# A change to a kernel

A Trainium2 kernel in raw Bass. Each change is traced through the code before it is run; then its result is given, and at the end why.

## The inputs

The reference program's inputs, by name, type and shape:

~~~text
x: float32 [32, 128, 256]
ctx_1024: float32 [32, 128, 256]
mask_BxSxS2_ff1: float32 [32, 128, 128]
L0_xattn_Wq: float32 [256, 256]
L0_xattn_bq: float32 [256]
L0_xattn_Wk: float32 [256, 256]
L0_xattn_bk: float32 [256]
L0_xattn_Wv: float32 [256, 256]
L0_xattn_bv: float32 [256]
L0_ffn_w1: float32 [1024, 256]
L0_ffn_b1: float32 [1024]
L0_ffn_w2: float32 [256, 1024]
L0_ffn_b2: float32 [256]
L1_xattn_Wq: float32 [256, 256]
L1_xattn_bq: float32 [256]
L1_xattn_Wk: float32 [256, 256]
L1_xattn_bk: float32 [256]
L1_xattn_Wv: float32 [256, 256]
L1_xattn_bv: float32 [256]
L1_xattn_Wo: float32 [256, 256]
L1_xattn_bo: float32 [256]
L1_ffn_router_w: float32 [8, 256]
L1_ffn_router_b: float32 [8]
L1_ffn_experts_inter: float32 [8, 256, 1024]
L1_ffn_experts_out: float32 [8, 1024, 256]
~~~

## The kernel

This version passes the check below. Parts that the changes do not touch are left out, as marked.

~~~python
from contextlib import ExitStack
import concourse.bass as bass
from concourse import mybir
F32 = mybir.dt.float32
F32R = mybir.dt.float32r
BF16 = mybir.dt.bfloat16
I32 = mybir.dt.int32
ALU = mybir.AluOpType
ACT = mybir.ActivationFunctionType
AX = mybir.AxisListType
P = 128
D = 256
KC = D // P
NH = 16
HD = D // NH
NI = 1024
IC = NI // P
NE = 8
B = 32
GB = 4
NG = B // GB
GT = GB * P
UH = 8
NU = GB * NH // UH
NT = 6
SR = NT * HD
EPS = 1e-5
MASKED = 10000.0
# ... lines 29 to 34 stand in the diff
WQ, WK, WV, WO = (0, 3), (1, 4), (2, 5), 6
def build(nc, x, ctxT, mask, wT, bq, bk, bv, bo, w1, w1T, b1, w2T, b2, rwT, rb, e1, e2, out):
# ... lines 37 to 44 left out
    with ctx:
        def sb(name, shape, dt=F32):
            return ctx.enter_context(nc.sbuf_tensor(name, shape, dt))
        def sem(name):
            return ctx.enter_context(nc.semaphore(name))
        w_hi = sb("w_hi", [P, 7, KC, D], F32R)
        w_lo = sb("w_lo", [P, 7, KC, D], F32R)
# ... lines 52 to 57 left out
        bv_sb = sb("bv_sb", [P, 2, D])
# ... lines 59 to 67 left out
        ones = sb("ones", [P, P])
        half = sb("half", [P, GB])
# ... lines 70 to 75 stand in the diff
        stats = sb("stats", [P, GB, 6])
        mv = sb("mv", [P, GB, 2])
# ... lines 78 to 81 left out
        xm_hi = sb("xm_hi", [P, KC, GT], F32R)
        xm_lo = sb("xm_lo", [P, KC, GT], F32R)
        c_raw = sb("c_raw", [P, KC, GT])
        c_hi = sb("c_hi", [P, KC, GT], F32R)
        c_lo = sb("c_lo", [P, KC, GT], F32R)
        pf = sb("pf", [P, KC, GT])
        parts = sb("parts", [P, 3, KC, GT], BF16)
        v_sb = sb("v_sb", [P, 2, GB, NH, HD + 1])
# ... lines 90 to 105 left out
        h_hi = sb("h_hi", [P, 3, GT], F32R)
        h_lo = sb("h_lo", [P, 3, GT], F32R)
        ew_raw = sb("ew_raw", [P, RING, 2 * D])
        ew_hi = sb("ew_hi", [P, RING, 2 * D], F32R)
        ew_lo = sb("ew_lo", [P, RING, 2 * D], F32R)
# ... lines 111 to 119 left out
        ps = ctx.enter_context(nc.psum_tensor("ps", [P, 8, 512], F32))
# ... lines 121 to 123 left out
        s_wload = [sem("s_wload_a"), sem("s_wload_b")]
# ... lines 125 to 127 left out
        s_whi = sem("s_weights_hi")
# ... lines 129 to 136 left out
        s_chi = sem("s_ctx_hi")
        s_clo = sem("s_ctx_lo")
        s_kvmm = sem("s_kv_products")
        s_vev = sem("s_v_evacuated")
        s_qmm = sem("s_q_products")
        s_pev = sem("s_projection_evacuated")
        s_ph = sem("s_part0")
# ... lines 144 to 146 left out
        s_scr = sem("s_parts_in_dram")
# ... lines 148 to 163 left out
        s_exp = sem("s_exp")
        s_pv = sem("s_pv")
# ... lines 166 to 184 left out
        s_fy = sem("s_ffn_scaled")
# ... lines 186 to 191 left out
        s_x3 = sem("s_x3")
# ... lines 193 to 199 left out
        s_ewhi = sem("s_expert_chunk_hi")
        s_ewlo = sem("s_expert_chunk_lo")
        s_m1 = sem("s_moe_up")
        s_mhhi = sem("s_moe_h_hi")
        s_mhlo = sem("s_moe_h_lo")
        s_m2 = sem("s_moe_down")
# ... lines 206 to 231 left out
        def count(value):
            return max(value, 0) if isinstance(value, int) else value
        def ln_index(stage, g):
            if stage == 3:
# ... lines 236 to 245 stand in the diff
            return 4 * g + 3 if isinstance(g, int) and g == NG - 1 else 4 * g + 4
# ... lines 247 to 276 left out
        def ln_scalar(act, t, hi):
            for c in range(KC):
                act.wait_ge(s_xtmm, KC * t + c + 1)
                act.activation(hi[:, c, :], ps[:, 6 + c, :], ACT.Copy).then_inc(s_xhi, 1)
        def split_products(pe, dst, l_hi, l_lo, r_hi, r_lo, n):
            terms = [(l, r) for c in range(n) for l, r in ((l_hi, r_hi), (l_hi, r_lo), (l_lo, r_hi))
                     for l, r in ((l(c), r(c)),)]
            for k, (l, r) in enumerate(terms):
                mm = pe.matmul(dst, l, r, start=(k == 0), stop=(k == len(terms) - 1))
            return mm
# ... lines 287 to 311 stand in the diff
            act.activation(c_hi[:], c_raw[:], ACT.Copy).then_inc(s_chi, 1)
# ... lines 313 to 326 stand in the diff
            for n in range(KC):
# ... lines 328 to 331 left out
                act.activation(pf[:, n, :], ps[:, n, :], ACT.Identity,
                               bias=bq_sb[:, l, n:n + 1], scale=QK_SCALE).then_inc(s_pev, 1)
        def q_tensor(pe, l, g, t):
            for c in range(KC):
                pe.wait_ge(s_xhi, KC * t + c + 1)
                for n in range(KC):
                    for w in (w_hi, w_lo):
                        pe.matmul(ps[:, n, :], w[:, WQ[l], c, n * P:(n + 1) * P], xT_hi[:, c, :],
                                  start=(c == 0 and w is w_hi), stop=False)
            pe.wait_ge(s_xlo, KC * t + KC)
            for n in range(KC):
                for c in range(KC):
# ... lines 344 to 353 stand in the diff
        def rest_pool(pool, p):
            pool.wait_ge(s_ph, p + 1)
            pool.tensor_tensor(pf[:], pf[:], parts[:, 0], ALU.subtract).then_inc(s_pr, 1)
        def part2_pool(pool, p):
            pool.wait_ge(s_pm, p + 1)
            pool.tensor_tensor(parts[:, 2], pf[:], parts[:, 1], ALU.subtract).then_inc(s_pl, 1)
        def v_vector(dve, l, g, batches):
            v = 2 * g + l
            for b in batches:
                dve.wait_ge(s_kvmm, 6 * v + KC + b + 1)
# ... lines 364 to 370 stand in the diff
            sp.wait_ge(s_pl, p + 1)
            sp.dma_start(scr.rearrange("t (c p) n -> p t c n", p=P), parts[:, :, :, :]).then_inc(s_scr, 16)
        def stack_load(sp, dst, scr, part_of, s, p, v, halves=(0, 1)):
            for hf_ in halves:
                if hf_ == 0:
                    sp.wait_ge(s_scr, 16 * (p + 1))
                cols = slice(hf_ * GT // 2, (hf_ + 1) * GT // 2)
                sp.wait_ge(s_stmm, count(NU * (v - 1) + NU // 2 * (hf_ + 1)))
                for j, part in enumerate(part_of):
                    sp.dma_start(dst[j * HD:(j + 1) * HD, :, cols],
                                 scr[part].rearrange("(h d) n -> d h n", d=HD)[:, :, cols]).then_inc(s[hf_], 16)
        def max_scores(pe, v, b, u, masked):
# ... lines 383 to 386 left out
            rows = slice(b * P, (b + 1) * P)
# ... lines 388 to 429 left out
        def transposed_out(pe, v, b):
            pe.wait_ge(s_pvc, GB * v + b + 1)
            pe.wait_ge(s_mtc, GB * v + min(b + 1 + AHEAD // 2, GB))
            pe.wait_ge(s_att, GB * v + b)
            for n in range(4):
                mm = pe.transpose(ps[:, 7, n * P:(n + 1) * P], pvs[:, b % 2, n * P:(n + 1) * P], ident[:])
            mm.then_inc(s_otmm, 1)
        def attention_products(pe, l, g, masked):
# ... lines 438 to 440 left out
            def scores_for_max(n):
                max_scores(pe, v, n // 2, n % 2, masked)
            def transposed_max(b):
                pe.wait_ge(s_mpk, GB * v + b + 1)
                pe.wait_ge(s_mtc, GB * v + b)
                if b == 0 and l == 0:
                    pe.wait_ge(s_wolo, KC * g)
                if b > AHEAD // 2:
                    pe.wait_ge(s_att, GB * v + b - AHEAD // 2)
                pe.transpose(ps_bf[0:2 * NH, 0:P], mpack[:, b % 2, :], identb[:]).then_inc(s_mtmm, 1)
            def shifted_scores(n):
                b, u = divmod(n, 2)
                j = NU * v + n
# ... lines 454 to 462 stand in the diff
                for k in range(UH):
# ... lines 464 to 471 left out
            def product_with_values(n):
                b, u = divmod(n, 2)
                pe.wait_ge(s_exp, NU * v + n + 1)
                if u == 0:
                    pe.wait_ge(s_pvc, GB * v + b)
                for k in range(UH):
                    h = UH * u + k
                    q = 32 * (h % 4)
# ... lines 480 to 490 stand in the diff
                    scores_for_max(n + AHEAD)
                if n + 1 < NU:
# ... lines 493 to 498 left out
        def attention_vector(dve, l, g, column=None):
            v = 2 * g + l
            def row_max(n):
                b, u = divmod(n, 2)
                for a in range(2):
                    dve.wait_ge(s_smm, 2 * (NU * v + n) + a + 1)
                    dve.tensor_reduce(mneg[:, b % 2, u * UH + 4 * a:u * UH + 4 * (a + 1)],
                                      ps[:, a, :].rearrange("p (h k) -> p h k", k=P),
                                      AX.X, ALU.max, negate=True).then_inc(s_max, 1)
                if u == 1:
                    dve.wait_ge(s_max, 2 * (NU * v + n + 1))
                    dve.wait_ge(s_mtmm, count(GB * v + b - 1))
                    dve.tensor_copy(mpack[:, b % 2, 0:NH], mneg[:, b % 2]).then_inc(s_mhi, 1)
                    dve.wait_ge(s_mhi, GB * v + b + 1)
                    dve.tensor_tensor(mpack[:, b % 2, NH:2 * NH], mneg[:, b % 2],
                                      mpack[:, b % 2, 0:NH], ALU.subtract).then_inc(s_mpk, 1)
            def normalise(b):
                dve.wait_ge(s_otmm, GB * v + b + 1)
                o = ps[:, 7, :].rearrange("p (h d) -> p h d", d=32)
                dve.reciprocal(rsum[:, b % 2, :], o[:, :, HD]).then_inc(s_rs, 1)
# ... lines 519 to 523 left out
                        dve.wait_ge(s_x1, GB * (g + 1))
# ... lines 525 to 534 stand in the diff
                if n % 2 == 0 and n > 0:
                    normalise(n // 2 - 1)
            normalise(GB - 1)
        def attention_scalar(act, l, g):
            v = 2 * g + l
            def max_copy(b):
                act.wait_ge(s_mtmm, GB * v + b + 1)
                act.wait_ge(s_mrow[b % 2], 32 * (2 * v + b // 2))
                act.activation(mrow[:, b % 2, :], ps_bf[0:2 * NH, 0:P], ACT.Copy).then_inc(s_mtc, 1)
            def exponential(n):
                j = NU * v + n
                act.wait_ge(s_stmm, j + 1)
                act.wait_ge(s_pv, count(j - 1))
                u = n % 2
                act.activation(prob[:, u, :], ps[:, 2 + 2 * u:4 + 2 * u, :], ACT.Exp).then_inc(s_exp, 1)
            def out_copy(b):
# ... lines 551 to 562 stand in the diff
                        max_copy((n + AHEAD) // 2)
        def attention_sync(sp, l, g):
            v = 2 * g + l
            for b in range(GB):
                sp.wait_ge(s_mtc, GB * v + b + 1)
# ... lines 568 to 576 stand in the diff
            dve.wait_ge(s_mask, 16 * (g + 1))
            dve.wait_ge(s_mflmm, g)
            dve.tensor_scalar(mdiff[:], mask_raw[:], 1.0, 0.0, ALU.not_equal, ALU.add,
                              accum_out=mcnt[:]).then_inc(s_mcnt, 1)
# ... lines 581 to 601 left out
        def ffn_tensor(pe, g, t):
# ... lines 603 to 607 left out
            def up(i):
                pe.wait_ge(s_gelu, IC * g + i - 1)
                up_part(i, xT_hi)
                up_part(i, xT_lo).then_inc(s_f1, 1)
            def down(i):
                for m, s in ((h_hi, s_fhi), (h_lo, s_flo)):
                    pe.wait_ge(s, IC * g + i + 1)
                    for b in range(GB):
                        mm = pe.matmul(ps[:, 2 + b // 2, (b % 2) * D:(b % 2 + 1) * D],
                                       m[:, i % 3, b * P:(b + 1) * P], sign2[:, i, :],
                                       start=(i == 0 and m is h_hi and b % 2 == 0),
                                       stop=(i == IC - 1 and m is h_lo), skip_group_check=True)
                mm.then_inc(s_f2, 1)
# ... lines 621 to 630 left out
        def ffn_scalar(act, g):
            for i in range(IC):
                act.wait_ge(s_f1, IC * g + i + 1)
                act.wait_ge(s_flo, count(IC * g + i - 1))
                if i == 0:
# ... lines 636 to 645 stand in the diff
                dve.wait_ge(s_fhi, n + 1)
                dve.tensor_tensor(h_lo[:, i % 3, :], hf[:, i % 2, :], h_hi[:, i % 3, :].bitcast(F32),
                                  ALU.subtract).then_inc(s_flo, 1)
# ... lines 649 to 651 left out
            for n in range(2):
                dve.tensor_tensor(y[:, 2 * n:2 * n + 2, :], ps[:, 2 + n, :].rearrange("p (b d) -> p b d", d=D),
                                  alpha2[:].unsqueeze(1).broadcast_to([P, 2, D]), ALU.mult).then_inc(s_fy, 1)
# ... lines 655 to 702 left out
        def router_tensor(pe, t):
            pe.wait_ge(s_xhi, KC * t + KC)
            pe.wait_ge(s_xlo, KC * t + KC)
            for b in range(GB):
                rows = slice(b * P, (b + 1) * P)
# ... lines 708 to 743 left out
        def expert_sync(sp, e, chunks):
            for i in chunks:
                n = IC * e + i
                r = i % RING
                if i >= RING:
                    sp.wait_ge(s_ewlo, n - RING + 1)
                sp.dma_start(ew_raw[:, r, 0:D].rearrange("p (c n) -> p c n", n=P), e1_c[e, i]).then_inc(s_ew[r], 16)
                sp.dma_start(ew_raw[:, r, D:2 * D], e2_c[e, i]).then_inc(s_ew[r], 16)
        def expert_split_scalar(act, e, i):
            n = IC * e + i
            r = i % RING
            act.wait_ge(s_ew[r], 32 * (2 * e + i // RING + 1))
            if i >= RING:
                act.wait_ge(s_m2, n - RING + 1)
            act.activation(ew_hi[:, r, :], ew_raw[:, r, :], ACT.Copy).then_inc(s_ewhi, 1)
        def expert_pool(pool, e, chunks):
            for i in chunks:
# ... lines 761 to 812 stand in the diff
                dve.scalar_tensor_tensor(out=acc[:, b], in0=ps[:, 4 + b // 2, (b % 2) * D:(b % 2 + 1) * D],
                                         scalar=column(b), in1=acc[:, b], op0=ALU.mult,
                                         op1=ALU.add).then_inc(s_macc, 1)
# ... lines 816 to 953 left out
        def _(sp):
# ... lines 955 to 959 left out
            for n in range(3):
                sp.dma_start(prob[:].rearrange("p u n -> p (u n)")[:, n * 2 * D:(n + 1) * 2 * D]
                             .rearrange("p (c d) -> p c d", d=D),
                             wT[4 + n].rearrange("(c p) d -> p c d", p=P)).then_inc(s_wload[1], 16)
            sp.dma_start(mask_raw[:], mask_g[0]).then_inc(s_mask, 16)
            sp.wait_ge(s_wlo, 1)
            sp.dma_start(ew_raw[:].rearrange("p r (a n) -> p (r a n)", a=1).rearrange("p (c n) -> p c n", c=KC),
                         w1T.rearrange("(c p) n -> p c n", p=P)).then_inc(s_wload[0], 16)
            sp.wait_ge(s_wlo, 2)
            sp.dma_start(prob[:].rearrange("p u n -> p (u n)").rearrange("p (i d) -> p i d", d=D),
                         w1.rearrange("(i p) d -> p i d", p=P)).then_inc(s_wload[1], 16)
            sp.wait_ge(s_whi, 3)
            sp.dma_start(ew_raw[:].rearrange("p r n -> p (r n)").rearrange("p (i d) -> p i d", d=D),
                         w2T.rearrange("(i p) d -> p i d", p=P)).then_inc(s_wload[0], 16)
            def store_k(l, g):
                scratch_store(sp, k_scr[l], key_split(l, g))
            def store_q(l, g):
                scratch_store(sp, q_scr[l], query_split(l, g))
            def load_k(l, g, halves=(0, 1)):
                stack_load(sp, ks, k_scr[l], K_PART, s_ks, key_split(l, g), 2 * g + l, halves)
            def load_q(l, g, halves=(0, 1)):
# ... lines 981 to 1007 stand in the diff
                        load_k(0, g + 1, (hf_,))
                        load_q(0, g + 1, (hf_,))
            store_k(0, 0)
            load_k(0, 0)
            store_q(0, 0)
            load_q(0, 0)
            body(0, False)
            with sp.Fori(1, NG - 1) as g:
                body(g, False)
            body(NG - 1, True)
            expert_sync(sp, NG - 1, range(IC))
            general(sp, general_sync)
            sp.wait_ge(s_macc, GB * NE)
# ... lines 1021 to 1024 left out
        def _(pool):
# ... lines 1026 to 1052 left out
            part2_pool(pool, 1)
            mask_pool(pool, 0)
            def store(g):
# ... lines 1056 to 1070 stand in the diff
                    part2_pool(pool, key_split(0, g + 1))
                bo_pool(pool, g, ln_index(2, g))
                if not last:
                    ln_pool(pool, ln_index(0, g + 1))
                rest_pool(pool, query_split(1, g))
                part2_pool(pool, query_split(1, g))
# ... lines 1077 to 1084 stand in the diff
            pool.wait_ge(s_x3, 2)
            pool.dma_start(acc[:], xr[:]).then_inc(s_out, 16)
            ln_pool(pool, ln_index(3, 0))
# ... lines 1088 to 1095 left out
        def _(act):
            act.wait_ge(s_small, SMALL)
            act.wait_ge(s_wload[0], 64)
            raw_a = ew_raw[:].rearrange("p r (c d) -> p r c d", d=D)
            raw_b = prob[:].rearrange("p u n -> p (u n)")
            act.activation(w_hi[:, 0:4], raw_a, ACT.Copy).then_inc(s_whi, 1)
            ctx_scalar(act, 0)
# ... lines 1103 to 1110 stand in the diff
            act.wait_ge(s_wload[0], 96)
            act.activation(sign2[:].rearrange("p i d -> p (i d)"), ew_raw[:].rearrange("p r n -> p (r n)"),
                           ACT.Sign).then_inc(s_whi, 1)
# ... lines 1114 to 1139 stand in the diff
            ln_scalar(act, ln_index(3, 0), xm_hi)
            router_scalar(act)
            with act.Fori(1, NG - 1) as g:
# ... lines 1143 to 1150 stand in the diff
            dve.memset(ps[:, 6, :], 0.0).then_inc(s_zero, 1)
            dve.memset(ks[SR:SR + 2, :, :], 1.0).then_inc(s_zero, 1)
# ... lines 1153 to 1156 left out
            dve.wait_ge(s_whi, 1)
            dve.tensor_tensor(w_lo[:, 0:4], raw_a, w_hi[:, 0:4].bitcast(F32), ALU.subtract).then_inc(s_wlo, 1)
            dve.wait_ge(s_whi, 2)
            dve.tensor_tensor(w_lo[:, 4:7].rearrange("p a c d -> p (a c d)"), raw_b[:, 0:6 * D],
                              w_hi[:, 4:7].rearrange("p a c d -> p (a c d)").bitcast(F32),
# ... lines 1162 to 1173 stand in the diff
            dve.tensor_reduce(alpha1[:], raw_b.rearrange("p (i d) -> p i d", d=D), AX.X, ALU.add,
                              apply_absolute_value=True).then_inc(s_alpha, 1)
            dve.wait_ge(s_alpha, 1)
            dve.tensor_scalar(alpha1[:], alpha1[:], 1.0 / D, None, ALU.mult).then_inc(s_alpha, 1)
            dve.wait_ge(s_whi, 5)
            dve.tensor_tensor(rw_lo[:], rw_raw[:], rw_hi[:].bitcast(F32), ALU.subtract).then_inc(s_wlo, 1)
            dve.wait_ge(s_a2mm, 1)
            dve.tensor_scalar(alpha2[:], ps[:, 5, 0:D], 1.0 / NI, None, ALU.mult).then_inc(s_alpha, 1)
# ... lines 1182 to 1207 stand in the diff
                    ln = ln_index(0, g + 1)
# ... lines 1209 to 1225 stand in the diff
                wo_vector(dve, g)
            body(0, False, None)
            dve.wait_ge(s_x3, 2)
# ... lines 1229 to 1233 left out
            dve.wait_ge(s_out, 16)
# ... lines 1235 to 1241 stand in the diff
        def _(pe):
# ... lines 1243 to 1248 left out
            pe.wait_ge(s_vev, GB)
# ... lines 1250 to 1257 left out
            pe.wait_ge(s_pev, 2 * KC)
            pe.wait_ge(s_xlo, KC)
# ... lines 1260 to 1270 stand in the diff
                    kv_tensor(pe, 0, g + 1)
                ln_tensor(pe, ln_index(2, g))
                if not last:
                    pe.wait_ge(s_vev, GB * (2 * g + 3))
                q_tensor(pe, 1, g, ln_index(2, g))
                if not last:
# ... lines 1277 to 1288 stand in the diff
                if not last:
# ... lines 1290 to 1295 left out
            pe.wait_ge(s_max, 2 * NU * 2)
            router_tensor(pe, ln_index(3, 0))
            router_count_tensor(pe)
            pe.wait_ge(s_carry, 1)
# ... lines 1300 to 1307 stand in the diff
CONSTS = 9
# ... lines 1309 to 1342 left out
~~~

## The check

Each version is built for the chip and then run in the instruction-level simulator with its race detector on. The run must end, and the outputs must be finite and agree with the reference within bounds. A version can fail by a data race, a semaphore race, a deadlock, NaN or inf, wrong values, a read of memory that it has not written, or a refusal by the build. The simulator fills memory that was never written with NaN and refuses most reads of bytes that still belong to an earlier tile.

## Change 1, to the kernel above

~~~diff
--- before.py
+++ after.py
@@ -29,6 +29,7 @@
 CAPACITY = B * P // NE
 RING = 4
 AHEAD = 6
+EARLY = 3
 QK_SCALE = float(HD) ** -0.5
 Q_PART = (0, 0, 1, 1, 0, 2)
 K_PART = (0, 1, 0, 1, 2, 0)
@@ -70,6 +71,7 @@
         eps = sb("eps", [P, GB])
         far = sb("far", [P, GB])
         carrier = sb("carrier", [P, 1])
+        warm = sb("warm", [P, 1])
         xa = sb("xa", [P, GB, D])
         xr = sb("xr", [P, GB, D])
         xn = sb("xn", [P, GB, D])
@@ -236,10 +238,15 @@
                 return 4
             late = 1 if not isinstance(g, int) or g > 1 or (g == 1 and stage > 0) else 0
             return 3 * g + stage + late
+        def g_is_later(g):
+            return not isinstance(g, int) or g > 0
         def key_split(l, g):
             if l == 1:
                 return 4 * g + 2
             return 0 if isinstance(g, int) and g == 0 else 4 * g - 1
+        def last_query_split(g):
+            last = isinstance(g, int) and g == NG - 1
+            return query_split(1, g) if last else query_split(0, g + 1)
         def query_split(l, g):
             if l == 0:
                 return 4 * g + 1
@@ -287,25 +294,28 @@
         def kv_tensor(pe, l, g):
             v = 2 * g + l
             p = key_split(l, g)
-            pe.wait_ge(s_chi, g + 1)
-            pe.wait_ge(s_clo, g + 1)
             for n in range(KC):
-                cols = slice(n * P, (n + 1) * P)
-                split_products(pe, ps[:, n, :],
-                               lambda c: w_hi[:, WK[l], c, cols], lambda c: w_lo[:, WK[l], c, cols],
-                               lambda c: c_hi[:, c, :], lambda c: c_lo[:, c, :], KC).then_inc(s_kvmm, 1)
-                if l == 1 and n == 0:
-                    transposed_out(pe, 2 * g, GB - 1)
+                key_products(pe, l, g, n, n)
             for b in range(GB):
-                rows = slice(b * P, (b + 1) * P)
                 if b < 2:
                     pe.wait_ge(s_pev, KC * p + b + 1)
                 else:
                     pe.wait_ge(s_vev, GB * v + b - 1)
-                split_products(pe, ps[:, b % 2, 0:D],
-                               lambda c: c_hi[:, c, rows], lambda c: c_lo[:, c, rows],
-                               lambda c: w_hi[:, WV[l], c, :], lambda c: w_lo[:, WV[l], c, :],
-                               KC).then_inc(s_kvmm, 1)
+                value_products(pe, l, g, b, ps[:, b % 2, 0:D])
+        def key_products(pe, l, g, n, bank):
+            pe.wait_ge(s_clo, g + 1)
+            cols = slice(n * P, (n + 1) * P)
+            split_products(pe, ps[:, bank, :],
+                           lambda c: w_hi[:, WK[l], c, cols], lambda c: w_lo[:, WK[l], c, cols],
+                           lambda c: c_hi[:, c, :], lambda c: c_lo[:, c, :], KC).then_inc(s_kvmm, 1)
+        def value_products(pe, l, g, b, dst):
+            rows = slice(b * P, (b + 1) * P)
+            split_products(pe, dst,
+                           lambda c: c_hi[:, c, rows], lambda c: c_lo[:, c, rows],
+                           lambda c: w_hi[:, WV[l], c, :], lambda c: w_lo[:, WV[l], c, :],
+                           KC).then_inc(s_kvmm, 1)
+        def value_place(l, b):
+            return ps[:, b % 2, 0:D] if l == 0 else ps[:, 4 + b // 2, (b % 2) * D:(b % 2 + 1) * D]
         def ctx_scalar(act, g):
             act.wait_ge(s_ctx, 16 * (g + 1))
             act.wait_ge(s_kvmm, 6 * 2 * g)
@@ -313,14 +323,15 @@
         def ctx_pool(pool, g):
             pool.wait_ge(s_chi, g + 1)
             pool.tensor_tensor(c_lo[:], c_raw[:], c_hi[:].bitcast(F32), ALU.subtract).then_inc(s_clo, 1)
-        def k_scalar(act, l, g):
+        def k_scalar(act, l, g, chunks=range(KC)):
             p = key_split(l, g)
+            first_bank = 0 if l == 0 else 2
             if l == 0:
                 act.wait_ge(s_flo, count(IC * g))
-            for n in range(KC):
+            for n in chunks:
                 act.wait_ge(s_kvmm, 6 * (2 * g + l) + n + 1)
                 act.wait_ge(s_pl, p)
-                act.activation(pf[:, n, :], ps[:, n, :], ACT.Identity,
+                act.activation(pf[:, n, :], ps[:, first_bank + n, :], ACT.Identity,
                                bias=bk_sb[:, l, n:n + 1]).then_inc(s_pev, 1)
         def q_scalar(act, l, g):
             p = query_split(l, g)
@@ -344,10 +355,10 @@
                     mm = pe.matmul(ps[:, n, :], w_hi[:, WQ[l], c, n * P:(n + 1) * P], xT_lo[:, c, :],
                                    start=False, stop=(c == KC - 1))
                 mm.then_inc(s_qmm, 1)
-        def part0_vector(dve, p):
-            dve.wait_ge(s_pev, KC * (p + 1))
-            dve.wait_ge(s_scr, 16 * p)
-            dve.tensor_copy(parts[:, 0], pf[:]).then_inc(s_ph, 1)
+        def part0_scalar(act, p):
+            act.wait_ge(s_pev, KC * (p + 1))
+            act.wait_ge(s_scr, 16 * p)
+            act.activation(parts[:, 0], pf[:], ACT.Copy).then_inc(s_ph, 1)
         def part1_vector(dve, p):
             dve.wait_ge(s_pr, p + 1)
             dve.tensor_copy(parts[:, 1], pf[:]).then_inc(s_pm, 1)
@@ -364,7 +375,7 @@
                 if b == 0:
                     dve.wait_ge(s_pv, count(NU * (v - 1)))
                 dve.tensor_tensor(v_sb[:, l, b, :, 0:HD],
-                                  ps[:, b % 2, 0:D].rearrange("p (h d) -> p h d", d=HD),
+                                  value_place(l, b).rearrange("p (h d) -> p h d", d=HD),
                                   bv_sb[:, l, :].rearrange("p (h d) -> p h d", d=HD),
                                   ALU.add).then_inc(s_vev, 1)
         def scratch_store(sp, scr, p):
@@ -454,9 +465,13 @@
                 pe.wait_ge(s_mrow[b % 2], 32 * (2 * v + b // 2 + 1))
                 pe.wait_ge(s_exp, count(j - 1))
                 if n == 0 and l == 0:
-                    pe.wait_ge(s_x3, 2 * g)
+                    pe.wait_ge(s_pev, KC * (key_split(1, g) + 1))
+                elif n == 1 and l == 0:
+                    pe.wait_ge(s_vev, GB * (v + 2))
+                elif n == 0 and g_is_later(g):
+                    pe.wait_ge(s_mhlo, IC * g)
                 elif n == 0:
-                    pe.wait_ge(s_fy, 2 * (g + 1))
+                    pe.wait_ge(s_fy, 2)
                 elif n == 1 and l == 1:
                     pe.wait_ge(s_macc, GB * g)
                 rows = slice(b * P, (b + 1) * P)
@@ -480,11 +495,50 @@
                     mm = pe.matmul(ps[q:q + HD + 1, 6, (h // 4) * P:(h // 4 + 1) * P],
                                    v_sb[:, l, b, h, :], prob[:, u, k * P:(k + 1) * P], start=True, stop=True)
                 mm.then_inc(s_pv, 1)
-            for n in range(AHEAD):
-                scores_for_max(n)
-                if n % 2 == 0 and n > 0:
-                    transposed_max(n // 2 - 1)
-            transposed_max(AHEAD // 2 - 1)
+            if l == 0:
+                scores_for_max(0)
+                scores_for_max(1)
+                pe.wait_ge(s_x3, 2 * g)
+                key_products(pe, 1, g, 0, 2)
+                scores_for_max(2)
+                transposed_max(0)
+                key_products(pe, 1, g, 1, 3)
+                scores_for_max(3)
+                scores_for_max(4)
+                transposed_max(1)
+                value_products(pe, 1, g, 0, value_place(1, 0))
+                value_products(pe, 1, g, 1, value_place(1, 1))
+                scores_for_max(5)
+                value_products(pe, 1, g, 2, value_place(1, 2))
+                value_products(pe, 1, g, 3, value_place(1, 3))
+                transposed_max(2)
+            else:
+                if g_is_later(g):
+                    pe.wait_ge(s_fy, 2 * (g + 1))
+                    expert_up(pe, g - 1, 3)
+                    expert_up(pe, g - 1, 4)
+                    expert_up(pe, g - 1, 5)
+                    expert_down(pe, g - 1, 3)
+                pe.wait_ge(s_pev, KC * (last_query_split(g) + 1))
+                scores_for_max(0)
+                if g_is_later(g):
+                    expert_up(pe, g - 1, 6)
+                    expert_down(pe, g - 1, 4)
+                scores_for_max(1)
+                if g_is_later(g):
+                    expert_up(pe, g - 1, 7)
+                    expert_down(pe, g - 1, 5)
+                scores_for_max(2)
+                transposed_max(0)
+                if g_is_later(g):
+                    expert_down(pe, g - 1, 6)
+                scores_for_max(3)
+                if g_is_later(g):
+                    expert_down(pe, g - 1, 7)
+                scores_for_max(4)
+                transposed_max(1)
+                scores_for_max(5)
+                transposed_max(2)
             shifted_scores(0)
             for n in range(NU):
                 if n + AHEAD < NU:
@@ -525,10 +579,25 @@
                 dve.tensor_tensor(att[:, b].rearrange("p (h d) -> p h d", d=HD), o[:, :, 0:HD],
                                   rsum[:, b % 2, :].unsqueeze(2).broadcast_to([P, NH, HD]),
                                   ALU.mult).then_inc(s_att, 1)
-            for n in range(AHEAD):
-                row_max(n)
-                if n == 3 and column is not None:
-                    expert_add(dve, g - 1, column)
+            if l == 0:
+                for n in range(AHEAD):
+                    row_max(n)
+                v_vector(dve, 1, g, range(GB))
+                part1_vector(dve, key_split(1, g))
+            else:
+                later = g_is_later(g)
+                if later:
+                    expert_low(dve, g - 1, 5)
+                row_max(0)
+                if later:
+                    expert_low(dve, g - 1, 6)
+                row_max(1)
+                if later:
+                    expert_low(dve, g - 1, 7)
+                for n in range(2, AHEAD):
+                    row_max(n)
+                    if n == 3 and later:
+                        expert_add(dve, g - 1, column)
             for n in range(NU):
                 if n + AHEAD < NU:
                     row_max(n + AHEAD)
@@ -551,12 +620,22 @@
                 act.wait_ge(s_pv, NU * v + 2 * b + 2)
                 act.wait_ge(s_otmm, count(GB * v + b - 1))
                 act.activation(pvs[:, b % 2, :], ps[:, 6, :], ACT.Copy).then_inc(s_pvc, 1)
-            for b in range(AHEAD // 2):
-                max_copy(b)
+            if l == 0:
+                k_scalar(act, 1, g, range(0, 1))
+                max_copy(0)
+                k_scalar(act, 1, g, range(1, 2))
+                part0_scalar(act, key_split(1, g))
+                max_copy(1)
+                max_copy(2)
+            else:
+                for b in range(AHEAD // 2):
+                    max_copy(b)
             exponential(0)
             for n in range(NU):
                 if n + 1 < NU:
                     exponential(n + 1)
+                if l == 0 and g_is_later(g) and 0 <= n - 3 < EARLY:
+                    expert_split_scalar(act, g - 1, n - 3)
                 if n % 2:
                     out_copy(n // 2)
                     if n + AHEAD < NU:
@@ -568,9 +647,13 @@
                 for k in range(2):
                     sp.dma_start(qs[SR + k:SR + k + 1, :, b * P:(b + 1) * P],
                                  mrow[k * NH:(k + 1) * NH, b % 2, :]).then_inc(s_mrow[b % 2], 16)
+                if l == 0 and b == AHEAD // 2 - 1 and g_is_later(g):
+                    expert_sync(sp, g - 1, range(RING))
         def x1_pool(pool, g):
             pool.wait_ge(s_out, 16 * g)
             for b in range(GB):
+                if g_is_later(g) and b < EARLY:
+                    expert_pool(pool, g - 1, range(b, b + 1))
                 pool.wait_ge(s_att, GB * 2 * g + b + 1)
                 pool.tensor_tensor(xr[:, b], xa[:, b], att[:, b], ALU.add).then_inc(s_x1, 1)
         def mask_vector(dve, g):
@@ -636,10 +719,14 @@
                     act.wait_ge(s_pl, 4 * g + 3)
                 act.activation(hf[:, i % 2, :], ps[:, i % 2, :], ACT.Gelu,
                                bias=b1_sb[:, i:i + 1], scale=alpha1[:, i:i + 1]).then_inc(s_gelu, 1)
+                if g_is_later(g) and 1 <= i <= 4:
+                    expert_split_scalar(act, g - 1, EARLY + i - 1)
         def ffn_vector(dve, g):
             for i in range(IC):
                 n = IC * g + i
                 dve.wait_ge(s_gelu, n + 1)
+                if g_is_later(g) and i < EARLY:
+                    dve.wait_ge(s_m2, n - IC + 1)
                 if i >= 3:
                     dve.wait_ge(s_f2, n - 2)
                 dve.tensor_copy(h_hi[:, i % 3, :], hf[:, i % 2, :]).then_inc(s_fhi, 1)
@@ -761,52 +848,42 @@
                 pool.wait_ge(s_ewhi, IC * e + i + 1)
                 pool.tensor_tensor(ew_lo[:, i % RING, :], ew_raw[:, i % RING, :],
                                    ew_hi[:, i % RING, :].bitcast(F32), ALU.subtract).then_inc(s_ewlo, 1)
-        def expert_tensor(pe, e):
-            def up(i):
-                n = IC * e + i
-                r = i % RING
-                if i >= 2:
-                    pe.wait_ge(s_mhlo, n - 1)
-                pe.wait_ge(s_ewhi, n + 1)
-                pe.wait_ge(s_ewlo, n + 1)
-                split_products(pe, ps[:, i % 2, :],
-                               lambda c: ew_hi[:, r, c * P:(c + 1) * P], lambda c: ew_lo[:, r, c * P:(c + 1) * P],
-                               lambda c: xm_hi[:, c, :], lambda c: xm_lo[:, c, :], KC).then_inc(s_m1, 1)
-            def down(i):
-                n = IC * e + i
-                r = i % RING
-                pe.wait_ge(s_mhhi, n + 1)
-                for k, (m, w) in enumerate(((h_hi, ew_hi), (h_hi, ew_lo), (h_lo, ew_hi))):
-                    if k == 2:
-                        pe.wait_ge(s_mhlo, n + 1)
-                    for b in range(GB):
-                        mm = pe.matmul(ps[:, 4 + b // 2, (b % 2) * D:(b % 2 + 1) * D],
-                                       m[:, i % 3, b * P:(b + 1) * P], w[:, r, D:2 * D],
-                                       start=(i == 0 and k == 0 and b % 2 == 0),
-                                       stop=(i == IC - 1 and k == 2), skip_group_check=True)
-                mm.then_inc(s_m2, 1)
-            up(0)
-            up(1)
-            for i in range(IC):
-                if i + 2 < IC:
-                    up(i + 2)
-                down(i)
-        def expert_scalar(act, e):
-            for i in range(IC):
-                n = IC * e + i
-                act.wait_ge(s_m1, n + 1)
-                if i >= 3:
-                    act.wait_ge(s_m2, n - 2)
-                act.activation(h_hi[:, i % 3, :], ps[:, i % 2, :], ACT.Relu).then_inc(s_mhhi, 1)
-                if i >= 1 and i - 1 + RING < IC:
-                    expert_split_scalar(act, e, i - 1 + RING)
-        def expert_vector(dve, e):
-            for i in range(IC):
-                n = IC * e + i
-                dve.wait_ge(s_mhhi, n + 1)
-                dve.scalar_tensor_tensor(out=h_lo[:, i % 3, :], in0=ps[:, i % 2, :], scalar=0.0,
-                                         in1=h_hi[:, i % 3, :].bitcast(F32), op0=ALU.max,
-                                         op1=ALU.subtract).then_inc(s_mhlo, 1)
+        def hidden_bank(i):
+            return i % 2 + (0 if i < EARLY else 2)
+        def expert_up(pe, e, i):
+            n = IC * e + i
+            r = i % RING
+            if i >= 2:
+                pe.wait_ge(s_mhlo, n - 1)
+            pe.wait_ge(s_ewhi, n + 1)
+            pe.wait_ge(s_ewlo, n + 1)
+            split_products(pe, ps[:, hidden_bank(i), :],
+                           lambda c: ew_hi[:, r, c * P:(c + 1) * P], lambda c: ew_lo[:, r, c * P:(c + 1) * P],
+                           lambda c: xm_hi[:, c, :], lambda c: xm_lo[:, c, :], KC).then_inc(s_m1, 1)
+        def expert_down(pe, e, i):
+            n = IC * e + i
+            r = i % RING
+            pe.wait_ge(s_mhhi, n + 1)
+            for k, (m, w) in enumerate(((h_hi, ew_hi), (h_hi, ew_lo), (h_lo, ew_hi))):
+                if k == 2:
+                    pe.wait_ge(s_mhlo, n + 1)
+                for b in range(GB):
+                    mm = pe.matmul(ps[:, 4 + b // 2, (b % 2) * D:(b % 2 + 1) * D],
+                                   m[:, i % 3, b * P:(b + 1) * P], w[:, r, D:2 * D],
+                                   start=(i == 0 and k == 0 and b % 2 == 0),
+                                   stop=(i == IC - 1 and k == 2), skip_group_check=True)
+            mm.then_inc(s_m2, 1)
+        def expert_relu(act, e, i):
+            n = IC * e + i
+            act.wait_ge(s_m1, n + 1)
+            if i >= 3:
+                act.wait_ge(s_m2, n - 2)
+            act.activation(h_hi[:, i % 3, :], ps[:, hidden_bank(i), :], ACT.Relu).then_inc(s_mhhi, 1)
+        def expert_low(dve, e, i):
+            dve.wait_ge(s_mhhi, IC * e + i + 1)
+            dve.scalar_tensor_tensor(out=h_lo[:, i % 3, :], in0=ps[:, hidden_bank(i), :], scalar=0.0,
+                                     in1=h_hi[:, i % 3, :].bitcast(F32), op0=ALU.max,
+                                     op1=ALU.subtract).then_inc(s_mhlo, 1)
         def expert_add(dve, e, column):
             dve.wait_ge(s_m2, IC * (e + 1))
             for b in range(GB):
@@ -981,27 +1058,24 @@
                 stack_load(sp, qs, q_scr[l], Q_PART, s_qs, query_split(l, g), 2 * g + l, halves)
             def body(g, last):
                 attention_sync(sp, 0, g)
+                store_k(1, g)
+                load_k(1, g)
                 if not last:
                     sp.wait_ge(s_clo, g + 1)
                     sp.dma_start(c_raw[:], ctx_g[g + 1]).then_inc(s_ctx, 16)
-                if not isinstance(g, int) or g > 0:
-                    expert_sync(sp, g - 1, range(RING))
-                if not last:
                     sp.wait_ge(s_x1, GB * (g + 1))
                     sp.dma_start(xa[:], x_g[g + 1]).then_inc(s_x, 16)
                     sp.wait_ge(s_mcnt, g + 1)
                     sp.wait_ge(s_mparts, g + 1)
                     sp.dma_start(mask_raw[:], mask_g[g + 1]).then_inc(s_mask, 16)
-                store_k(1, g)
-                load_k(1, g)
+                if g_is_later(g):
+                    expert_sync(sp, g - 1, range(RING, IC))
                 if not last:
                     store_k(0, g + 1)
                 store_q(1, g)
                 load_q(1, g)
                 if not last:
                     store_q(0, g + 1)
-                if not isinstance(g, int) or g > 0:
-                    expert_sync(sp, g - 1, range(RING, IC))
                 attention_sync(sp, 1, g)
                 if not last:
                     for hf_ in range(2):
@@ -1056,15 +1130,15 @@
                 pool.wait_ge(s_x3, 2 * (g + 1))
                 pool.dma_start(out_g[g], xr[:]).then_inc(s_out, 16)
             def body(g, last):
+                rest_pool(pool, key_split(1, g))
+                part2_pool(pool, key_split(1, g))
                 x1_pool(pool, g)
                 ln_pool(pool, ln_index(1, g))
-                rest_pool(pool, key_split(1, g))
-                part2_pool(pool, key_split(1, g))
                 b2_pool(pool, g, ln_index(1, g))
                 if not last:
                     ctx_pool(pool, g + 1)
-                if not isinstance(g, int) or g > 0:
-                    expert_pool(pool, g - 1, range(RING))
+                if g_is_later(g):
+                    expert_pool(pool, g - 1, range(EARLY, IC - 1))
                 ln_pool(pool, ln_index(2, g))
                 if not last:
                     rest_pool(pool, key_split(0, g + 1))
@@ -1077,8 +1151,8 @@
                 if not last:
                     rest_pool(pool, query_split(0, g + 1))
                     part2_pool(pool, query_split(0, g + 1))
-                if not isinstance(g, int) or g > 0:
-                    expert_pool(pool, g - 1, range(RING, IC))
+                if g_is_later(g):
+                    expert_pool(pool, g - 1, range(IC - 1, IC))
                 if not last:
                     mask_pool(pool, g + 1)
             body(0, False)
@@ -1103,8 +1177,10 @@
             act.wait_ge(s_wload[1], 48)
             act.activation(w_hi[:, 4:7].rearrange("p a c d -> p (a c d)"), raw_b[:, 0:6 * D], ACT.Copy).then_inc(s_whi, 1)
             k_scalar(act, 0, 0)
+            part0_scalar(act, 0)
             ln_scalar(act, 0, xT_hi)
             q_scalar(act, 0, 0)
+            part0_scalar(act, 1)
             act.wait_ge(s_wload[0], 80)
             act.activation(sign1[:].rearrange("p c n -> p (c n)"), ew_raw[:].rearrange("p r n -> p (r n)"),
                            ACT.Sign).then_inc(s_whi, 1)
@@ -1114,26 +1190,39 @@
             act.activation(rw_hi[:], rw_raw[:], ACT.Copy).then_inc(s_whi, 1)
             act.wait_ge(s_alpha, 1)
             act.activation(raw_b, ew_raw[:].rearrange("p r n -> p (r n)"), ACT.Abs).then_inc(s_abs, 1)
+            def table(function):
+                act.activation(warm[:], half[:, 0:1], function)
             def body(g, last):
                 attention_scalar(act, 0, g)
-                k_scalar(act, 1, g)
-                if not isinstance(g, int) or g > 0:
-                    for i in range(RING):
-                        expert_split_scalar(act, g - 1, i)
+                table(ACT.Gelu)
+                if g_is_later(g):
+                    for i in range(EARLY):
+                        expert_relu(act, g - 1, i)
                 ln_scalar(act, ln_index(1, g), xT_hi)
                 if not last:
                     ctx_scalar(act, g + 1)
                 ffn_scalar(act, g)
+                table(ACT.Exp)
                 if not last:
                     k_scalar(act, 0, g + 1)
+                    part0_scalar(act, key_split(0, g + 1))
                 ln_scalar(act, ln_index(2, g), xT_hi)
                 q_scalar(act, 1, g)
+                part0_scalar(act, query_split(1, g))
                 if not last:
                     ln_scalar(act, ln_index(0, g + 1), xT_hi)
                     q_scalar(act, 0, g + 1)
-                if not isinstance(g, int) or g > 0:
+                if g_is_later(g):
                     act.wait_ge(s_f2, IC * (g + 1))
-                    expert_scalar(act, g - 1)
+                    expert_relu(act, g - 1, 3)
+                    expert_relu(act, g - 1, 4)
+                if not last:
+                    part0_scalar(act, query_split(0, g + 1))
+                if g_is_later(g):
+                    expert_relu(act, g - 1, 5)
+                    expert_split_scalar(act, g - 1, IC - 1)
+                    expert_relu(act, g - 1, 6)
+                    expert_relu(act, g - 1, 7)
                 attention_scalar(act, 1, g)
                 wo_scalar(act, g)
             body(0, False)
@@ -1143,8 +1232,11 @@
                 body(g, False)
             body(NG - 1, True)
             for i in range(RING):
-                expert_split_scalar(act, NG - 1, i)
-            expert_scalar(act, NG - 1)
+                expert_split_scalar(act, NE - 1, i)
+            for i in range(IC):
+                expert_relu(act, NE - 1, i)
+                if 1 <= i <= RING:
+                    expert_split_scalar(act, NE - 1, RING + i - 1)
             general(act, general_scalar)
         @block.vector
         def _(dve):
@@ -1162,12 +1254,10 @@
                               ALU.subtract).then_inc(s_wlo, 1)
             dve.wait_ge(s_x, 16)
             ln_stats(dve, xa, 0)
-            part0_vector(dve, 0)
             part1_vector(dve, 0)
             v_vector(dve, 0, 0, range(GB))
             ln_norm(dve, xa, 0)
             ln_low(dve, 0, xT_hi, xT_lo)
-            part0_vector(dve, 1)
             part1_vector(dve, 1)
             mask_vector(dve, 0)
             dve.wait_ge(s_wload[1], 64)
@@ -1182,26 +1272,25 @@
             mask_flag_vector(dve, 0)
             def body(g, last, column):
                 attention_vector(dve, 0, g)
-                ln, p = ln_index(1, g), key_split(1, g)
+                ln = ln_index(1, g)
+                if g_is_later(g):
+                    expert_low(dve, g - 1, 0)
                 dve.wait_ge(s_x1, GB * (g + 1))
                 ln_stats(dve, xr, ln)
-                part0_vector(dve, p)
-                v_vector(dve, 1, g, range(0, 2))
+                if g_is_later(g):
+                    expert_low(dve, g - 1, 1)
+                    expert_low(dve, g - 1, 2)
                 ln_norm(dve, xr, ln)
-                part1_vector(dve, p)
-                v_vector(dve, 1, g, range(2, GB))
                 ln_low(dve, ln, xT_hi, xT_lo)
                 ffn_vector(dve, g)
                 ln = ln_index(2, g)
                 dve.wait_ge(s_x2, 2 * (g + 1))
                 ln_stats(dve, xr, ln)
                 if not last:
-                    p = key_split(0, g + 1)
-                    part0_vector(dve, p)
                     v_vector(dve, 0, g + 1, range(0, 2))
                 ln_norm(dve, xr, ln)
                 if not last:
-                    part1_vector(dve, p)
+                    part1_vector(dve, key_split(0, g + 1))
                     v_vector(dve, 0, g + 1, range(2, GB))
                 ln_low(dve, ln, xT_hi, xT_lo)
                 if not last:
@@ -1209,17 +1298,15 @@
                     dve.wait_ge(s_x, 16 * (g + 2))
                     ln_stats(dve, xa, ln)
                     ln_norm(dve, xa, ln)
-                p = query_split(1, g)
-                part0_vector(dve, p)
-                part1_vector(dve, p)
+                    mask_vector(dve, g + 1)
+                part1_vector(dve, query_split(1, g))
                 if not last:
                     ln_low(dve, ln, xT_hi, xT_lo)
-                    p = query_split(0, g + 1)
-                    part0_vector(dve, p)
-                    part1_vector(dve, p)
-                    mask_vector(dve, g + 1)
-                if column is not None:
-                    expert_vector(dve, g - 1)
+                if g_is_later(g):
+                    expert_low(dve, g - 1, 3)
+                    expert_low(dve, g - 1, 4)
+                if not last:
+                    part1_vector(dve, query_split(0, g + 1))
                 attention_vector(dve, 1, g, column)
                 if not last:
                     mask_flag_vector(dve, g + 1)
@@ -1235,7 +1322,8 @@
             with dve.Fori(1, NG - 1) as g:
                 body(g, False, lambda b: route[:, b, bass.ds(g - 1, 1)])
             body(NG - 1, True, lambda b: route[:, b, NG - 2:NG - 1])
-            expert_vector(dve, NG - 1)
+            for i in range(IC):
+                expert_low(dve, NE - 1, i)
             expert_add(dve, NG - 1, lambda b: route[:, b, NG - 1:NG])
             general(dve, general_vector)
         @block.tensor
@@ -1260,11 +1348,19 @@
             def body(g, last):
                 attention_tensor(pe, 0, g)
                 pe.wait_ge(s_max, 2 * NU * (2 * g + 1))
-                kv_tensor(pe, 1, g)
+                pe.wait_ge(s_exp, NU * (2 * g + 1))
+                if g_is_later(g):
+                    expert_up(pe, g - 1, 0)
+                transposed_out(pe, 2 * g, GB - 1)
+                if g_is_later(g):
+                    expert_up(pe, g - 1, 1)
+                    expert_up(pe, g - 1, 2)
+                    for i in range(EARLY):
+                        expert_down(pe, g - 1, i)
                 pe.wait_ge(s_att, GB * (2 * g + 1))
                 ln_tensor(pe, ln_index(1, g))
-                pe.wait_ge(s_vev, GB * (2 * g + 2))
-                pe.wait_ge(s_exp, NU * (2 * g + 1))
+                if g_is_later(g):
+                    pe.wait_ge(s_mhlo, IC * g - IC + EARLY)
                 ffn_tensor(pe, g, ln_index(1, g))
                 pe.wait_ge(s_gelu, IC * (g + 1))
                 if not last:
@@ -1277,12 +1373,6 @@
                     ln_tensor(pe, ln_index(0, g + 1))
                     pe.wait_ge(s_pev, KC * (query_split(1, g) + 1))
                     q_tensor(pe, 0, g + 1, ln_index(0, g + 1))
-                    pe.wait_ge(s_pev, KC * (query_split(0, g + 1) + 1))
-                else:
-                    pe.wait_ge(s_pev, KC * (query_split(1, g) + 1))
-                if not isinstance(g, int) or g > 0:
-                    expert_tensor(pe, g - 1)
-                    pe.wait_ge(s_mhlo, IC * g)
                 attention_tensor(pe, 1, g)
                 transposed_out(pe, 2 * g + 1, GB - 1)
                 pe.wait_ge(s_exp, NU * (2 * g + 2))
@@ -1300,8 +1390,13 @@
             with pe.Fori(1, NG - 1) as g:
                 body(g, False)
             body(NG - 1, True)
-            expert_tensor(pe, NG - 1)
             pe.wait_ge(s_x3, 2 * NG)
+            expert_up(pe, NE - 1, 0)
+            expert_up(pe, NE - 1, 1)
+            for i in range(IC):
+                if i + 2 < IC:
+                    expert_up(pe, NE - 1, i + 2)
+                expert_down(pe, NE - 1, i)
             pe.wait_ge(s_macc, GB * NE)
             general(pe, general_tensor)
 SMALL = 16 * 9
~~~

### Trace

1. Hunks in order.
 - Adds `EARLY = 3`, a `warm` tile, `g_is_later` and `last_query_split`.
 - Splits `kv_tensor` into `key_products` and `value_products`. For l=1, keys go to PSUM banks 2 and 3 and values to banks 4 and 5 through `value_place`.
 - `k_scalar` takes chunks and a first bank. Part 0 moves from Vector to Scalar.
 - `shifted_scores` waits change: s_pev, s_vev, s_mhlo, s_fy.
 - `attention_products` interleaves l=1 projections (l=0 pass) and expert chunks 3 to 7 (l=1 pass). Vector and Scalar attention follow it.
 - SP loads expert chunks 0 to 3 inside `attention_sync`. `x1_pool` takes chunks 0 to 2.
 - FFN takes splits 3 to 6 and a wait on s_m2. Expert code becomes per-chunk, with `hidden_bank`.
 - The bodies of all engines and PE's tail are reordered.

2. Space and operands. `warm` is [P, 1] fp32, so growth is tiny. `table` reads `half[:, 0:1]` on Scalar. Its writer is in unprinted lines, but body code runs after long semaphore chains. `warm` is never read. Between its repeated writes ScalarE waits on counts, such as `s_f1` and `s_stmm`, that follow its own later increments, so they are ordered. The bf16 output of `part0_scalar` goes to SBUF, so the PSUM narrow-write rule is not touched.

3. Split counts. Do the p indices still come in order? key(0,0)=0, query(0,0)=1, key(1,0)=2, key(0,1)=3, then query(1,0), then query(0,1)=5. Scalar issues `part0_scalar` in that order. At g=0, p=2 waits s_pev >= 6 and s_scr >= 32. The store of split 1 was issued before body 0, so both are met. Pool's `rest_pool(key_split(1, g))` now stands first in the body, and Vector's part 1 follows six row maxima. No cycle.

4. Expert loads. Chunks 0 to 3 carry no slot wait. May `ew_raw` still be in use by the previous expert's chunks 4 to 7? SP first waits `s_mtc >= 8g + 3`. That needs PE's `transposed_max(2)` of v=2g, which PE issues after the previous l=1 pass, where `expert_up(pe, g - 1, 7)` waited on s_ewlo. Pool's last subtraction is therefore complete. The same chain covers `ew_hi`, `ew_lo` and `h_hi` slots 0 to 2.

5. FFN period at g=1, e=0. Scalar splits 3,4,5,6 at i=1..4. Split 4 needs s_m2 >= 1, 5 needs 2, 6 needs 3, and PE issued downs 0 to 2 before FFN. SP load 4 needs s_ewlo >= 1, and load 7 needs s_ewlo >= 4, which Pool gives after split 3. Splits 4 to 6 do not need Pool's chunk 3, so the loop is open. `ffn_vector` reuses h slots 0 to 2 only after s_m2 >= 1,2,3. `expert_relu(3)` comes after `s_f2 >= 16`.

6. The accumulator in banks 4 and 5. Downs 0 to 2 start there after `s_exp >= NU * (2g + 1)`, so the exponentials have finished reading. FFN uses banks 0 to 3, projections 0 and 1, normalisation 6 and 7. Chunks 3 to 7 hide in banks 3,2,3,2,3, after `s_fy >= 2 * (g + 1)`. Up 5 overwrites bank 3 only once s_mhlo reaches 8e+4. The printed lines put no other writer there. `shifted_scores(0)` for l=1 waits s_mhlo >= 8g, and shifted 1 waits s_macc.

7. Deadlock in the l=1 pass. PE: up 3, 4, 5, down 3, scores 0, up 6, down 4, scores 1, up 7, down 5, scores 2. Up 7 needs s_ewlo 8e+8, hence split 7 on Scalar, which needs s_m2 8e+4 (down 3, earlier). Relu 6 needs down 3 and relu 7 needs down 4. Vector's order is low 5, row 0, low 6, row 1, low 7, and each requirement precedes it on PE. Row 1 needs scores 1, which precede up 7. The path goes forward.

8. Keys in the l=0 pass. Key 0 writes bank 2 after `s_x3 >= 2 * g`, and key 1 writes bank 3. Scalar reads each alone. `shifted_scores(0)` waits `s_pev >= KC * (key_split(1, g) + 1)`, so the reuse is ordered.

9. Values in the l=0 pass. `value_place(1, b)` gives b=0: bank 4 columns 0 to 255; b=1: bank 4 columns 256 to 511; b=2 and b=3: the two halves of bank 5. The former code alternated banks 0 and 1, and for b >= 2 PE waited `s_vev >= GB * v + b - 1`. The new calls have no wait between b=0 and b=1, nor between b=2 and b=3. Vector reads value b after `s_kvmm >= 6 * v + KC + b + 1`, which is reached as soon as value b alone is complete. Can Vector read one half while PE writes the other?

10. For bank 4 the answer is no. `v_vector` follows `row_max(5)`, which waits for scores 5. PE issues scores 5 after value 1, and matmuls complete in order.

11. For bank 5, PE issues scores 5, value 2, value 3. At g=0, v=1, Vector's read for b=2 waits s_kvmm >= 6+2+3 = 11, supplied by value 2. Value 3 raises it to 12. Between 11 and 12 PE may be writing `ps[:, 5, 256:512]` while Vector reads `ps[:, 5, 0:256]`. PE waits on nothing of Vector's before value 3, and Vector waits on nothing of value 3 before that read. All 128 partitions are used, so every quadrant is shared. The Trainium skill's PSUM page says a TensorE write and a VectorE read of one bank and quadrant at once collide even on disjoint columns, and asks for guarding by bank.

12. Does timing hide it? Vector still has the last reductions, the mpack pair and values 0 and 1 to do before b=2, while PE has two six-matmul groups. Overlap may be missed in a given run, but no semaphore imposes that. The bytes are disjoint, so a byte-only check would see nothing; a check of bank order would find the pair. Value 3's start flag clears only written-bits of a finished group, so value 2's data survives.

13. Tail, e=7. PE waits s_x3 before banks 2 and 3. Splits 4 to 7 follow relus 1 to 4, and downs 0 to 3 precede the ups that need them. Up 5 needs split 5, issued after relu 2. It ends.

14. Weighing: counts, slots and waits elsewhere close. What remains is the unordered pair in bank 5, in every group from g=0: value 3's write against Vector's read of value 2. The forecast is a data race of the bank-conflict kind. The doubt is whether the simulated timing or the detector's granularity exposes it.

Verdict before the run: it fails with a data race (chance of passing: 43 in 100).

### Result

The version deadlocked.

~~~text
DeadlockException: Deadlock detected!
simulate(): machine quiescent with 45 timeline(s) still parked — deadlock:
  core 0 I-1069: parked on SemWait { wait: SyncWait { sync_type: semaphore, id: 124, ant_name: Some("s_parts_in_dram"), wait_mode: sem_ge_imm, wait_value: Some(16), wait_reg: None }, receive_overhead_ns: 8 }
  core 0 I-2074: parked on SemWait { wait: SyncWait { sync_type: semaphore, id: 121, ant_name: Some("s_rest0"), wait_mode: sem_ge_imm, wait_value: Some(2), wait_reg: None }, receive_overhead_ns: 7 }
  core 0 I-3574: parked on SemWait { wait: SyncWait { sync_type: semaphore, id: 107, ant_name: Some("s_abs_w2"), wait_mode: sem_ge_imm, wait_value: Some(1), wait_reg: None }, receive_overhead_ns: 29 }
[cut]
~~~

## Trying a fix

The printed part of the message, which is cut, shows waits for s_parts_in_dram >= 16, s_rest0 >= 2 and s_abs_w2 >= 1. The first fits `part0_scalar(act, 1)`, which waits for the store of split 0. SP issues that store in `store_k(0, 0)`, behind `sp.wait_ge(s_whi, 3)`. The third s_whi increment is Scalar's `sign1` activation, which the change put behind the new `part0_scalar(act, 1)`: a cycle. The s_rest0 wait is `part1_vector(dve, 1)`, starved of split 1; s_abs_w2 likely belongs to PE's `alpha2` product. The repair can release s_whi 3 before Scalar waits for the store. Part 0 must still precede `act.wait_ge(s_alpha, 1)`, since Vector reduces `alpha1` only after `part1_vector(dve, 1)`. Directly after `sign1` meets both. In the bodies the store that each part 0 needs has no such cycle.

~~~diff
--- before.py
+++ after.py
@@ -1181,8 +1181,8 @@
             ln_scalar(act, 0, xT_hi)
             q_scalar(act, 0, 0)
-            part0_scalar(act, 1)
             act.wait_ge(s_wload[0], 80)
             act.activation(sign1[:].rearrange("p c n -> p (c n)"), ew_raw[:].rearrange("p r n -> p (r n)"),
                            ACT.Sign).then_inc(s_whi, 1)
+            part0_scalar(act, 1)
             act.wait_ge(s_wload[0], 96)
             act.activation(sign2[:].rearrange("p i d -> p (i d)"), ew_raw[:].rearrange("p r n -> p (r n)"),
~~~

The `sign1` load waits only for s_wlo 1, so s_whi reaches 3, SP issues the w2T load and then the store of split 0, and part 0 of split 1 follows before the s_alpha wait. No count or space changes. The deadlock hid everything after the setup: the unordered bank 5 pair of step 11 is untouched and may show as a race, and left-out waits may hold another cycle. Those two doubts keep the chance moderate. Chance of passing: 66 in 100.

The patched version failed with a data race.

~~~text
PsumBankConflict: PSUM bank conflict (core 0): DVE READ(ps) and the earlier PE WRITE(ps) both use PSUM bank 5, partitions 0-31, and nothing orders them: the earlier instruction is PE instruction #151 and engine DVE is only synchronized with PE instructions through #145. Two engines may not access one 2048-byte PSUM bank within the same 32-partition quadrant at the same time, reads included and whether or not their bytes overlap (here partitions 0-127 on PE and 0-127 on DVE): the bank is one single-ported RAM per partition and the hardware does not arbitrate. On trn2 the NEFF runs to completion and NRT reports TRAINIUM_NC_ERROR_TYPE_PSUM_COLLISION (NRT_EXEC_COMPLETED_WITH_ERR, code 1004), a colliding read can return corrupted data and a colliding Activation or DVE write is mostly dropped; measured for every pairing of a PE write, an Activation read or write and a DVE read or write in one block, clean across quadrants and across banks. Order the two with a semaphore wait, or put them on different banks. (neuron-cc's scheduler fences such pairs, in a pass concourse does not run; Tile se
~~~

### A second try, on top of the first

The first try holds: the deadlock is gone, and the fault it hid shows. The message, cut at its end, names a DVE read and the earlier PE write #151 in bank 5, with DVE synchronised only through PE #145. The difference is six, one six-matmul value group: the pair of step 11, Vector reading value 2 while value 3 is written. The change caused it: `value_place` packs values 2 and 3 into one bank, while `v_vector` still waits for one value, `6 * v + KC + b + 1`. The read of a half can be made to follow both writes. For l=1 the count becomes 6v + KC + 2 for b of 0 and 1, and 6v + KC + 4 for b of 2 and 3, so bank 4 no longer leans on `row_max(5)`. For l=0, PE itself waits for s_vev, so its counts must stay. Waiting on Vector leaves PE's stream free.

~~~diff
--- before.py
+++ after.py
@@ -372,5 +372,5 @@
             v = 2 * g + l
             for b in batches:
-                dve.wait_ge(s_kvmm, 6 * v + KC + b + 1)
+                dve.wait_ge(s_kvmm, 6 * v + KC + (b + 1 if l == 0 else b // 2 * 2 + 2))
                 if b == 0:
                     dve.wait_ge(s_pv, count(NU * (v - 1)))
~~~

At g=0 the read of value 2 now waits for s_kvmm 12, which value 3 gives. PE needs nothing of Vector's between scores 5 and value 3, so no cycle forms. The next writer of banks 4 and 5, `shifted_scores(1)`, waits for s_vev. Expert banks and ring slots appear ordered. The risk is another hidden bank pair or cycle in later groups, since this run stopped early. Chance of passing: 77 in 100.

The patched version passed the check.

The run confirms that both patches together end cleanly and pass; it was not run on a chip. They cure both faults. The last one gives up only the collision-prone overlap of Vector's read of value 2 with PE's write of value 3; a PE wait for `s_vev` before value 3 would also do. The second try's "so its counts must stay" is false: for l=0, paired counts would add order but no cycle.

## Why change 1 failed

Two rules decide the case. An in-order queue that waits for an increment must not hold behind that wait a signal which the increment needs. That rule comes from the code. Before the change the `s_scr` wait of split 1 stood on Vector, in `part0_vector(dve, 1)`, so Scalar reached `sign1` freely. A chip would hang too: the Trainium skill's page on debugging hangs names unsatisfiable semaphore waits as a cause.

The second fault falls under the bank rule of step 11. Before the change, alternating banks 0 and 1, with PE's waits for `s_vev` from b=2 on, kept each value's read apart from the next write to the same bank.

The trace in hindsight. Step 3 went wrong. It checked p=2 and said "The store of split 1 was issued before body 0, so both are met", taking the prologue for granted. No step visited `part0_scalar(act, 1)` or asked what SP must pass before `store_k(0, 0)`. Step 3's "No cycle" and step 14's claim that counts and waits elsewhere close are therefore false. The verdict's data race exists, but it is not how this version failed.

Steps 9 to 11 hold. The failing version stopped before the body and could not test them; the run after the first try reported that very pair in bank 5. That settles the doubt of steps 12 and 14 about timing and the detector's granularity. In the patched version Vector's b=2 read starts at `s_kvmm` 12 for v=1, so both halves are written first.

To carry over. When a step that carries a semaphore wait moves to another engine's in-order queue, list what that queue signals after it, and check in the start-up code as well as the body that the awaited increment does not depend on those signals. When two results come to share a PSUM bank and quadrant, order another engine's read of one against the write of the other, in either direction, even where their bytes are disjoint.
